# A change to a kernel

A Trainium2 kernel in raw Bass. Each change is traced through the code before it is run; then its result is given, and at the end why.

## The inputs

From the reference program:

~~~python
kernel_name = 'mk_conv_attn_hybrid_d2_conv_nhwc768_r4_7e7bc7'
~~~

The reference program's inputs, by name, type and shape:

~~~text
x: float32 [8, 32, 32, 192]
L0_conv_qkv_w: float32 [192, 576]
L0_conv_qkv_b: float32 [576]
L0_conv_proj_w: float32 [192, 192]
L0_conv_proj_b: float32 [192]
L0_conv_rel_pos_h: float32 [63, 16]
L0_conv_rel_pos_w: float32 [63, 16]
L1_attn_Wq: float32 [192, 192]
L1_attn_bq: float32 [192]
L1_attn_Wk: float32 [192, 192]
L1_attn_bk: float32 [192]
L1_attn_Wv: float32 [192, 192]
L1_attn_bv: float32 [192]
L1_ffn_W1: float32 [16, 192, 192]
L1_ffn_b1: float32 [16, 192]
L1_ffn_W2: float32 [16, 192, 192]
L1_ffn_b2: float32 [16, 192]
L1_ffn_Wg: float32 [16, 192]
L1_ffn_bg: float32 [16]
~~~

## The kernel

This version passes the check below. Parts that the changes do not touch are left out, as marked.

~~~python
from contextlib import ExitStack
import concourse.bass as bass
import numpy as np
from concourse import mybir
F32 = mybir.dt.float32
F16 = mybir.dt.float16
I32 = mybir.dt.int32
ALU = mybir.AluOpType
ACT = mybir.ActivationFunctionType
AX = mybir.AxisListType
P = 128
B, HI, WI, C = 8, 32, 32, 192
L = HI * WI
T = B * L
NH, HD = 12, 16
GH = 4
NG = NH // GH
STEPS = B * NG
CC = C // 2
KT = L // P
QH = L // 512
VW = 2 * HD
REL = HI + WI
PAIR = 2 * L
ROUNDS = T // PAIR
NCH = 3
GROUPS = 32
MAXSCALE = 64.0
E_N = 16
def make_identity(nc, pool, ident, done):
    nc.gpsimd.memset(ident[:, :], 0.0).then_inc(done, 1)
    pool.wait_ge(done, 1)
    nc.gpsimd.affine_select(out=ident[:, :], in_=ident[:, :], compare_op=ALU.not_equal, fill=1.0,
                            base=0, pattern=[[-1, P]], channel_multiplier=1).then_inc(done, 1)
def attention(nc, name, rel, scale, QK, RL, RLH, VN, OD, onehot_dram, head, early=None):
    QR = (3 if rel else 4) * HD
    R = QR + (2 * WI if rel else 0)
    RH = R + 1
    KR = RH + (8 if rel else 0)
    NA = 2 if rel else 1
    MR = 64
    BLK = QH * KT
    UNITS = GH * KT
    HALVES = 2 * UNITS
    PER_BLK = HALVES // BLK
    MAXBLK = BLK - 3
    EARLY = PER_BLK * (BLK - MAXBLK)
    ITERS = STEPS // 2
    with ExitStack() as ctx:
        def sb(n, shape, dt):
            return ctx.enter_context(nc.sbuf_tensor(f"{name}_{n}", shape, dt))
        def sem(n):
            return ctx.enter_context(nc.semaphore(f"{name}_{n}"))
# ... lines 54 to 61 left out
        KM = [head.KM, sb("kmax1", [P, 2, L], F16)]
        V = [sb(f"v{i}", [P, KT, GH, VW], F32) for i in range(2)]
        PT = sb("probs", [P, 2, GH, 512], F32)
        MX = [head.MX, sb("halfmax1", [P, UNITS, 2], F32)]
        MC, MT, ident = head.MC, head.MT, head.ident
        OT = sb("outT", [P, QH, 512], F32)
        RC = sb("recip", [P, 4 * GH, 1], F32)
        OS = sb("out", [P, QH, 4 * GH, HD], F32)
        psS = ctx.enter_context(nc.psum_tensor(f"{name}_psS", [P, 4, 512], F32))
        psR = ctx.enter_context(nc.psum_tensor(f"{name}_psR", [P, 3, 512], F32))
        psO = ctx.enter_context(nc.psum_tensor(f"{name}_psO", [P, 512], F32))
        const_done = sem("const_done")
        const_dma = sem("const_dma")
        const_km = [head.const_km, sem("const_km1")]
        loaded = [sem(f"loaded{i}") for i in range(2)]
        loadedm = [head.loadedm, sem("loadedm1")]
        relrow = [sem(f"relrow{c}") for c in range(2)]
        mrow = sem("mrow")
        scores = sem("scores")
        exped = sem("exped")
        pvdone = sem("pvdone")
        ring_full = sem("ring_full")
        ring_free = sem("ring_free")
        maxed = sem("maxed")
        otc = sem("otc")
        recips = sem("recips")
        paced = sem("paced")
        stored = [sem(f"stored{i}") for i in range(QH)]
        TERMS = ((0, 0), (0, 1), (1, 0)) if rel else ((0, 0), (0, 1), (1, 0), (1, 1))
        NLOAD = ((NA + 1) * 3 + NA * 3 + 2) if rel else 2 * 4 + 2
        NLOADM = 2 * (2 + 2 + 3) if rel else 2 * 2 * 4
        NROW = NA
        CONSTS = 16 * 2 * (11 if rel else 1)
        NREL = 6
        SCORES, PVS, HALFS = 2 * BLK, BLK, QH
        def jobs_of(u, first, last):
            after = [[] for _ in range(BLK + 1)]
            for blk in range(BLK):
                offset, j = (1, EARLY + PER_BLK * blk) if blk < MAXBLK else (2, PER_BLK * (blk - MAXBLK))
                if not (last and u + offset >= 2):
                    after[blk] += [("max", j + i, offset) for i in range(PER_BLK)]
            if not (last and u == 1):
                after[MAXBLK].insert(2, ("rows",))
            after[KT + 2].append(("back", 0, 0))
            if not (first and u == 0):
                after[2].append(("back", -1, 1))
            if last and u == 1:
                after[BLK].append(("back", 0, 1))
            return after
        FIRST = [("max", j, 0) for j in range(HALVES)] + [("rows",)] + [("max", j, 1) for j in range(EARLY)]
        PROLOGUE = len(FIRST)
        def number(first, last):
            at, out = 0, []
            for u in range(2):
                after = []
                for js in jobs_of(u, first, last):
                    after.append([(at + n, j) for n, j in enumerate(js)])
                    at += len(js)
                out.append(after)
            return out, at
        JOBS_FIRST, N_FIRST = number(True, False)
        JOBS, N_BODY = number(False, False)
        JOBS_LAST, _ = number(False, True)
        BASE0 = PROLOGUE
        BASE1 = PROLOGUE + N_FIRST
        def base_of(i):
            return BASE1 + (i - 1) * N_BODY
# ... lines 129 to 140 left out
        def max_of(j):
            r, half, p, qt = j % 2, j // 2 % 2, j // 4 % 2, j // 8
            return r, half, p, qt, r * 16 + p * 8 + qt
        block = ctx.enter_context(nc.Block())
# ... lines 145 to 163 left out
            def load_values(s, buf, part):
                x = slice(KT // 2 * part, KT // 2 * part + KT // 2)
                pool.dma_start(V[buf][:, x, :, :], VN[s][:, x, :, :]).then_inc(loaded[buf], 16)
# ... lines 167 to 207 left out
            def step(s, u, last):
                for blk in range(BLK):
                    pool.wait_ge(pvdone, s * PVS + blk + 2)
                    nc.gpsimd.sem_inc(paced, 1)
                    if not last:
                        load_maxima(s + 2, u, blk)
                    load(s + 1, 1 - u, blk)
# ... lines 215 to 220 left out
            def row_of_maxima(buf, free):
                sp.wait_ge(ring_free, free)
                for c in range(NA):
                    sp.dma_start(A[buf][c][R:R + 1, :, :].rearrange("o h (t q) -> o (h t) q", q=P), MT[:, :])\
                      .then_inc(mrow, 16)
# ... lines 226 to 231 left out
            def store(s, qh, base, n):
                sp.wait_ge(ring_free, base + n + 4)
                sp.dma_start(OD[s][:, 4 * qh:4 * qh + 4, :],
                             OS[:, qh, :, :].rearrange("p (t h) d -> p t (h d)", t=4)).then_inc(stored[qh], 16)
# ... lines 236 to 294 left out
        def _(pe):
            def job(jn, j, base, slot, free, buf, halves, rows):
                pe.wait_ge(ring_free, base + free)
                if j[0] == "max":
                    r, half, p, qt, _ = max_of(j[1])
                    b = (buf + j[2]) % 2
                    at = slice(64 * r, 64 * r + MR)
                    mm = nc.tensor.matmul(psR[:, slot, :], AM[b][half][at, p, P * qt:P * qt + P],
                                          KM[b][at, p, 512 * half:512 * half + 512], start=True, stop=True)
                elif j[0] == "rows":
                    pe.wait_ge(maxed, rows + 1)
                    mm = nc.tensor.transpose(psR[0:UNITS, slot, 0:P], MC[:, :], ident[:, :])
                else:
                    pe.wait_ge(otc, halves + QH * j[1] + j[2] + 2)
                    for qt in range(4):
                        mm = nc.tensor.transpose(psR[:, slot, P * qt:P * qt + P],
                                                 OT[:, j[2], P * qt:P * qt + P], ident[:, :])
                mm.then_inc(ring_full, 1)
            def scores_pair(buf, kt, qh, pair, n, pairs):
                pe.wait_ge(exped, pairs + n + 1)
                for j in range(2):
                    keys, queries = slice(P * kt, P * kt + P), slice(512 * qh, 512 * qh + 512)
                    h = 2 * pair + j
                    mm = nc.tensor.matmul(psS[:, (2 * n + j) % 4, :], K[buf][:, h, keys], A[buf][kt % NA][:, h, queries],
                                          start=True, stop=True)
                mm.then_inc(scores, 1)
            def pv(buf, blk, blks, halves):
                kt, qh = blk % KT, blk // KT
                pe.wait_ge(exped, 2 * (blks + blk + 1) + 2)
                if kt == 0:
                    pe.wait_ge(otc, halves + qh + 1)
                for h in range(GH):
                    mm = nc.tensor.matmul(psO[32 * h:32 * h + 32, :], V[buf][:, kt, h, :], PT[:, blk % 2, h, :],
                                          start=(kt == 0), stop=(kt == KT - 1))
                mm.then_inc(pvdone, 1)
            def step(i, u, jobs, base, first, last, slot, free):
                s = 2 * i + u
                blks, halves = s * BLK, s * QH
                pe.wait_ge(mrow, s * (16 * NROW) + 16 * NROW)
                pe.wait_ge(loaded[u], i * (16 * NLOAD) + 16 * NLOAD)
                for blk in range(BLK):
                    kt, qh = blk % KT, blk // KT
# ... lines 337 to 377 left out
        def _(act):
            head.wait_projected(act)
            nc.scalar.sem_inc(exped, 2)
            nc.scalar.sem_inc(otc, 1)
            def copy_out(s, qh, before):
                act.wait_ge(pvdone, s * PVS + KT * (qh + 1) + 2)
                if before is not None:
                    act.wait_ge(ring_free, before + 4)
                nc.scalar.copy(OT[:, qh, :], psO[:, :]).then_inc(otc, 1)
            def step(i, u, first, last, before):
                s = 2 * i + u
                for n in range(2 * BLK):
                    blk, pair = n // 2, n % 2
                    act.wait_ge(scores, s * SCORES + n + 1)
                    act.wait_ge(pvdone, s * PVS + blk + 1)
                    b0 = 2 * n % 4
                    nc.scalar.activation(PT[:, blk % 2, 2 * pair:2 * pair + 2, :], psS[:, b0:b0 + 2, :], ACT.Exp,
                                         scale=scale).then_inc(exped, 1)
                    if n == 1 and not (first and u == 0):
                        copy_out(s - 1, 1, before(u - 1, 1))
                    if n == 2 * KT + 1:
                        copy_out(s, 0, before(u, 0))
                if last and u == 1:
                    copy_out(s, 1, before(u, 1))
            def before_first(u, qh):
                if u == 0:
                    return None
                return BASE0 + back_number(JOBS_FIRST, 0, 0, 0) if qh == 0 else BASE0 + back_number(JOBS_FIRST, 1, -1, 1)
            def before_in(base, prior, prior_jobs, jobs):
                def f(u, qh):
                    if qh == 0:
                        return base + back_number(jobs, 0, 0, 0) if u == 1 else prior + back_number(prior_jobs, 1, 0, 0)
                    if u == -1:
                        return prior + back_number(prior_jobs, 1, -1, 1)
                    return base + back_number(jobs, u, -1, 1)
                return f
            for u in range(2):
                step(0, u, True, False, before_first)
            step_1 = before_in(base_of(1), BASE0, JOBS_FIRST, JOBS)
# ... lines 417 to 425 left out
        def _(dve):
            nc.vector.sem_inc(pvdone, 2)
            nc.vector.sem_inc(ring_free, 3)
            def job(jn, j, base, slot, buf, steps):
                dve.wait_ge(ring_full, base + jn + 1)
                if j[0] == "max":
                    r, half, p, qt, unit = max_of(j[1])
                    mx = MX[(buf + j[2]) % 2]
                    nc.vector.tensor_reduce(mx[:, unit, half:half + 1], psR[:, slot, :], AX.X, ALU.max)\
                        .then_inc(ring_free, 1)
                    if j[1] == HALVES - 1:
                        dve.wait_ge(ring_free, base + jn + 4)
                        nc.vector.tensor_tensor(MC[:, :], mx[:, :, 0], mx[:, :, 1], ALU.max).then_inc(maxed, 1)
                elif j[0] == "rows":
                    if steps is not None:
                        dve.wait_ge(mrow, steps * (16 * NROW) + 16 * NROW)
                    nc.vector.tensor_scalar(MT[:, :], psR[0:UNITS, slot, 0:P], -1.0 / MAXSCALE, None, ALU.mult)\
                        .then_inc(ring_free, 1)
                else:
                    qh, half = j[2], steps * QH + j[1] * QH + j[2]
                    o = psR[:, slot, :].rearrange("p (x v) -> p x v", v=VW)
                    dve.wait_ge(ring_free, base + jn + 3)
                    nc.vector.reciprocal(RC[:, :, :], o[:, :, HD:HD + 1]).then_inc(recips, 1)
                    dve.wait_ge(recips, half + 1)
                    dve.wait_ge(stored[qh], steps * 16 + (16 * j[1] + 16))
                    nc.vector.tensor_tensor(OS[:, qh, :, :], o[:, :, 0:HD], RC[:, :, :].to_broadcast([P, 4 * GH, HD]),
                                            ALU.mult).then_inc(ring_free, 1)
            for n, j in enumerate(FIRST):
                job(n, j, 0, first_slot(n), 0, None)
            def step(i, u, jobs, base, slot):
                for js in jobs[u]:
                    for jn, j in js:
                        job(jn, j, base, slot(jn), u, 2 * i + u)
            for u in range(2):
                step(0, u, JOBS_FIRST, BASE0, lambda n: first_slot(BASE0 + n))
            with dve.Fori(1, ITERS - 1) as i:
                for u in range(2):
# ... lines 463 to 468 stand in the diff
    RX = 8
    EPS = 1e-5
    with ExitStack() as ctx:
        def sb(n, shape, dt=F32):
            return ctx.enter_context(nc.sbuf_tensor(f"{name}_{n}", shape, dt))
        def ps(n, shape):
            return ctx.enter_context(nc.psum_tensor(f"{name}_{n}", shape, F32))
        def sem(n):
            return ctx.enter_context(nc.semaphore(f"{name}_{n}"))
        def stored():
            return [sb(f"half{i}", [P, NCH, PAIR], F16) for i in range(2)], sb("v", [P, NT, NH, VW])
        if not first:
            HL, VT = stored()
            X = sb("x", [P, NT, C])
        XN = sb("xnT", [CC, 2, PAIR])
        QF = sb("qk", [P, NCH, PAIR])
        if first:
            X = sb("xT", [CC, 2, PAIR])
        else:
            O = sb("attn", [P, NT, C])
            XM = sb("xm", [P, NT, C])
        WQK = sb("wqk", [CC, 2, 2 * C])
        WV = sb("wv", [CC, 2, C])
        BV2 = sb("bv", [P, 2 * C])
        if first:
            RT = sb("relT", [P, 2, 2 * HI - 1, GH])
            RTS = [sb(f"relThalf{i}", [P, 2, 2 * HI - 1, GH], F16) for i in range(2)]
# ... lines 496 to 498 left out
        SC = sb("sc", [P, NCH])
        psQ = ps("psQ", [P, 2, 512])
        psV = ps("psV", [P, 2, 512])
        psR = ps("psR", [P, 4, 512])
        PROJ = [psV[:, 0, :], psV[:, 1, :], psR[:, 0, :], psR[:, 1, :]]
# ... lines 504 to 517 left out
        if first:
# ... lines 519 to 525 left out
            HALF = sb("half", [CC, 4])
# ... lines 527 to 531 left out
            XS = range(0, HI, RX)
            BANKS = ([(g, hw, x0, 64 * g) for hw in range(2) for x0 in XS for g in range(2)] +
# ... lines 534 to 542 left out
        else:
            OTs = sb("attnT", [CC, 2, 2, P])
            WP = sb("wproj", [CC, 2, C])
# ... lines 546 to 549 left out
            HALF = sb("half", [P, NT])
            RS = sb("rstd", [P, NT])
            ident = sb("ident", [P, P])
# ... lines 553 to 596 left out
        block = ctx.enter_context(nc.Block())
        @block.sync
        def _(sp):
# ... lines 600 to 608 left out
            if first:
                sp.dma_start(G[:, :], CONST["group"]).then_inc(wload, 16)
                sp.wait_ge(preset, 3)
                for r in range(2):
                    for h in range(GH):
                        for hw in range(2):
                            row = 64 * r + HD * h
# ... lines 616 to 854 left out
        def _(dve):
# ... lines 856 to 921 left out
            def low_half(j, m, tokens=slice(0, PAIR)):
                dve.wait_ge(hi, j * NCH + m + 1)
                dve.wait_ge(qkst, j * 192 + 16)
                half = nc.vector.scalar_tensor_tensor(HL[1][:, m, tokens], QF[:, m, tokens], SC[:, m:m + 1],
# ... lines 926 to 982 left out
CM = C + 2
EMPTY = 1 << 20
def route(nc, name, early, ON, WG, BG, X3, SLOTS, TR, IXA):
    NT = PAIR // P
    EPS = 1e-5
    with ExitStack() as ctx:
        def sb(n, shape, dt=F32):
            return ctx.enter_context(nc.sbuf_tensor(f"{name}_{n}", shape, dt))
        def ps(n, shape):
            return ctx.enter_context(nc.psum_tensor(f"{name}_{n}", shape, F32))
        def sem(n):
            return ctx.enter_context(nc.semaphore(f"{name}_{n}"))
        XR = early.X
        Os = [early.O, sb("attn", [P, 2, NG, KT, GH * HD])]
        XT = sb("xT", [CC, 2, PAIR])
# ... lines 998 to 1000 left out
        HALF = sb("half", [P, NT, 1])
# ... lines 1002 to 1013 left out
        PW = sb("place", [P, NT, E_N])
# ... lines 1015 to 1018 left out
        TRI = sb("before", [P, P])
        ONE = sb("ones", [P, P])
        ident = sb("ident", [P, P])
# ... lines 1022 to 1060 left out
        NM = 4
# ... lines 1062 to 1064 left out
        block = ctx.enter_context(nc.Block())
# ... lines 1066 to 1176 left out
        def _(act):
            for r in range(ROUNDS):
                for n in range(NT // 2):
                    act.wait_ge(xtp, r * (NT // 2) + (n + 1))
                    for t in range(2):
                        a = nc.scalar.copy(XT[:, :, P * (2 * n + t):P * (2 * n + t + 1)],
                                           psT[0:CC, n % 4, 2 * P * t:2 * P * t + 2 * P]
                                           .rearrange("p (c t) -> p c t", c=2))
                    a.then_inc(xts, 1)
        @block.vector
        def _(dve):
# ... lines 1188 to 1190 left out
            def normalise(r):
                X, at = XR[:, tiles(r), :], r * NM
                dve.wait_ge(oload[r % 2], r // 2 * 96 + 96)
                for b in range(2):
                    x = X[:, KT * b:KT * b + KT, 0:C].rearrange("p t (g c) -> p t g c", g=NG)
                    ins = nc.vector.tensor_tensor(x, x, Os[r % 2][:, b].rearrange("p g t c -> p t g c"), ALU.add)
# ... lines 1197 to 1258 left out
            def step(at, ins):
                ins.then_inc(fin, 1)
                dve.wait_ge(fin, at)
# ... lines 1262 to 1283 left out
def experts(nc, name, X3, W, wl, WDONE, TLs, IXA, OUT):
# ... lines 1285 to 1288 left out
    with ExitStack() as ctx:
        def sb(n, shape, dt=F32):
            return ctx.enter_context(nc.sbuf_tensor(f"{name}_{n}", shape, dt))
        def ps(n, shape):
            return ctx.enter_context(nc.psum_tensor(f"{name}_{n}", shape, F32))
        def sem(n):
            return ctx.enter_context(nc.semaphore(f"{name}_{n}"))
# ... lines 1296 to 1298 left out
        XM = sb("xm", [P, 2, C])
        XT = sb("xmT", [CC + 1, 2, 2, P])
# ... lines 1301 to 1303 left out
        ident = sb("ident", [P, P])
# ... lines 1305 to 1312 left out
        free = sem("free")
# ... lines 1314 to 1323 left out
        block = ctx.enter_context(nc.Block())
        @block.gpsimd
        def _(pool):
# ... lines 1327 to 1340 left out
            for i in range(1):
# ... lines 1342 to 1357 left out
                nc.gpsimd.sem_inc(gate, 1)
        @block.tensor
        def _(pe):
            pe.wait_ge(made, 5)
            pe.wait_ge(wl, WDONE)
            def turn(dst, src, done):
                for c in range(2):
                    mm = nc.tensor.transpose(dst[0:CC, P * c:P * c + P], src[:, CC * c:CC * c + CC], ident[:, :])
                mm.then_inc(done, 1)
            def layer(dst, xT, w, e, done):
                for c in range(2):
                    k = CC + c
                    mm = nc.tensor.matmul(dst[:, 0:C], xT[0:k, c, :], w[0:k, c, bass.ds(e, 1), :]
                                          .rearrange("p o n -> p (o n)"), start=(c == 0), stop=(c == 1))
                mm.then_inc(done, 1)
# ... lines 1373 to 1397 left out
        def _(act):
            nc.scalar.sem_inc(xts, 2)
            nc.scalar.sem_inc(hs, 2)
            nc.scalar.sem_inc(hts, 2)
            act.wait_ge(made, 5)
            def to_sbuf(dst, src, done):
                nc.scalar.copy(dst[0:CC], src[0:CC, 0:2 * P].rearrange("p (c t) -> p c t", c=2)).then_inc(done, 1)
# ... lines 1405 to 1417 left out
                        act.wait_ge(htp, n + (m + 1))
                        act.wait_ge(yp, n + (m + 1))
                        to_sbuf(HT[:, m % 2], psG[:, m % 2, :], hts)
        @block.vector
        def _(dve):
            nc.vector.sem_inc(xtp, 2)
            nc.vector.sem_inc(hp, 2)
            nc.vector.sem_inc(yp, 2)
            nc.vector.sem_inc(ys, 2)
            for i in range(1):
                n = i * UN
                for k in range(UN + 4):
                    if k < UN:
                        q, p = k % NB, k % 2
                        dve.wait_ge(got[q], i * (16 * UN // NB) + 16 * (k // NB + 1))
                        dve.wait_ge(xtp, n + (k + 1))
                        nc.vector.tensor_scalar(XM[:, p, :], XG[:, q, 0:C], XG[:, q, C:C + 1], XG[:, q, C + 1:CM],
                                                ALU.subtract, ALU.mult).then_inc(xm, 1)
                    if k >= 4:
                        m = k - 4
                        dve.wait_ge(yp, n + (m + 1 + 2))
                        dve.wait_ge(free, n + (m + 1))
                        nc.vector.tensor_tensor(Y[:, m % NB, :], psY[:, m % 2, 0:C], XG[:, m % NB, 0:C], ALU.add)\
                            .then_inc(ys, 1)
class Head:
    def __init__(self, nc, ctx, name, rel, QK, RL, RLH, onehot):
        def sb(n, shape, dt):
            return ctx.enter_context(nc.sbuf_tensor(f"{name}_{n}", shape, dt))
# ... lines 1446 to 1459 stand in the diff
        self.LAST = 96 + (192 if rel else 0)
    def wait_projected(self, engine):
        engine.wait_ge(self.qkst, ROUNDS * 192 + 16)
# ... lines 1463 to 1484 stand in the diff
            for half in range(2):
                cols = slice(512 * half, 512 * half + 512)
                pool.dma_start(KM[at + WI:64 * r + 64, :, cols], every(onehot[16 * half:16 * half + 16, cols], 2))\
                    .then_inc(self.const_km, 16)
        pool.wait_ge(self.xst, 384 + 16)
        for r in range(2):
            at = 64 * r
            pool.dma_start(KM[at:at + HD, :, :], pair(0, 1, r)).then_inc(self.loadedm, 16)
            for half in range(2):
                am = self.AM[half]
                pool.dma_start(am[at:at + HD, :, :], pair(0, 0, r)).then_inc(self.loadedm, 16)
                pool.dma_start(am[at + HD:at + HD + WI, :, :],
                               self.RL[0, 0].rearrange("(k r p) t -> r k p t", p=2, r=2)[r]).then_inc(self.loadedm, 16)
                pool.dma_start(am[at + HD + WI:at + 64, :, :],
                               self.RLH[0].rearrange("x i (k r p) t -> i r x k (p t)", p=2, r=2)
                               [0, r, 4 * half:4 * half + 4]).then_inc(self.loadedm, 16)
class Early:
    per = 6
    XDONE = 16 * (STEPS // 2 - 1)
    WDONE = 16 * 6
    def __init__(self, nc, ctx, X2, weights):
        self.X = ctx.enter_context(nc.sbuf_tensor("f_x", [P, T // P, CM], F32))
        self.W = [ctx.enter_context(nc.sbuf_tensor(f"f_w{i}", [CC + 1, 2, E_N, C], F32)) for i in (1, 2)]
        self.O = ctx.enter_context(nc.sbuf_tensor("f_attn", [P, 2, NG, KT, GH * HD], F32))
        self.xl = ctx.enter_context(nc.semaphore("f_xl"))
        self.ol = ctx.enter_context(nc.semaphore("f_ol"))
        self.wl = ctx.enter_context(nc.semaphore("f_wl"))
        self.X2, self.given = X2, weights
    def tokens(self, sp, t0, n):
        sp.dma_start(self.X[:, bass.ds(t0, n), 0:C],
                     self.X2[bass.ds(t0 * P, n * P), :].rearrange("(t p) c -> p t c", p=P)).then_inc(self.xl, 16)
    def attn(self, sp, OD, n):
        sp.dma_start(self.O[:, n // NG, n % NG, :, :], OD[n]).then_inc(self.ol, 16)
    def weights(self, sp, i, part):
        w, (wt, bias) = self.W[i], self.given[i]
        if part < 2:
            sp.dma_start(w[0:CC, part], wt.rearrange("(c p) e n -> c p e n", p=CC)[part]).then_inc(self.wl, 16)
        else:
            sp.dma_start(w[CC:CC + 1, 1], bias.rearrange("(o e) n -> o e n", o=1)).then_inc(self.wl, 16)
def hybrid_block(nc, a, out):
    def dram(n, shape, dt=F32):
        return nc.dram_tensor(n, shape, dt, kind=DRAM_KIND).ap()
    QK1 = dram("qk1", (STEPS, 2, 2, GH * HD, L), F16)
    RL1 = dram("rel1", (STEPS, 2, P, L), F16)
    RLH1 = dram("relh1", (STEPS, KT, 2, 4 * GH, L), F16)
    VN1 = dram("v1", (STEPS, P, KT, GH, VW))
    O1 = dram("attn1", (STEPS, P, KT, GH * HD))
    X2 = dram("x2", (T, C))
    QK2 = dram("qk2", (STEPS, 2, 2, GH * HD, L), F16)
    VN2 = dram("v2", (STEPS, P, KT, GH, VW))
    O2 = dram("attn2", (STEPS, P, KT, GH * HD))
    X3 = dram("x3", (T, CM))
    SLOTS = dram("slots", (LIST, 1), I32)
    const = {"group": a["group"], "sc": a["sc1"]}
    with ExitStack() as ctx:
        head = Head(nc, ctx, "h1", True, QK1, RL1, RLH1, a["onehot"])
        project(nc, "p1", True, a["xT"], {"wqk": a["c_wqk"], "bqk": a["c_bqk"], "wv": a["c_wv"], "bv": a["c_bv"],
                                          "relT": a["relT"]}, const, QK1, VN1, head, RL=RL1, RLH=RLH1)
        attention(nc, "a1", True, 1.0, QK1, RL1, RLH1, VN1, O1, a["onehot"], head)
    const = {"group": a["group"], "sc": a["sc2"]}
    with ExitStack() as ctx:
        head = Head(nc, ctx, "h2", False, QK2, None, None, a["onehot"])
        project(nc, "p2", False, a["x"], {"wqk": a["a_wqk"], "bqk": a["a_bqk"], "wv": a["a_wv"], "bv": a["a_bv"],
                                          "proj_w": a["proj_w"], "proj_b": a["proj_b"]}, const, QK2, VN2, head,
                ON=O1, X2=X2)
# ... lines 1550 to 1556 stand in the diff
def constants():
    t = np.arange(L)
    onehot = np.zeros((REL + 2, L), np.float16)
    onehot[t // WI, t] = 1
    onehot[HI + t % WI, t] = 1
    onehot[REL] = MAXSCALE
    c = np.arange(CC)
    n = C // GROUPS
    group = ((c[:, None] // n == c[None, :] // n) / n).astype(np.float32)
    rows = np.arange(NCH)[None, :] * P + np.arange(P)[:, None]
    sc1 = np.where(rows < C, 1.0, HD ** -0.5).astype(np.float32)
    return {"onehot": onehot, "group": group, "sc1": sc1, "sc2": np.ones((P, NCH), np.float32)}
def kernel(**inputs):
    import concourse.bacc as _bacc
    from concourse.bass_utils import run_bass_kernel_spmd as _run
    i = {k: np.asarray(v) for k, v in inputs.items()}
    x = i["x"].reshape(T, C)
    qkv_w, qkv_b = i["L0_conv_qkv_w"], i["L0_conv_qkv_b"]
    given = {
        "x": x, "xT": x.T,
        "c_wqk": qkv_w[:, :2 * C], "c_bqk": qkv_b[:2 * C], "c_wv": qkv_w[:, 2 * C:], "c_bv": qkv_b[2 * C:],
        "relT": np.stack([i["L0_conv_rel_pos_h"][::-1].T, i["L0_conv_rel_pos_w"][::-1].T]),
        "proj_w": i["L0_conv_proj_w"], "proj_b": i["L0_conv_proj_b"],
        "a_wqk": np.concatenate([i["L1_attn_Wq"], i["L1_attn_Wk"]], 1),
        "a_bqk": np.concatenate([i["L1_attn_bq"], i["L1_attn_bk"]]),
        "a_wv": i["L1_attn_Wv"], "a_bv": i["L1_attn_bv"],
        "wg": i["L1_ffn_Wg"].T, "bg": i["L1_ffn_bg"],
        "w1": i["L1_ffn_W1"].transpose(2, 0, 1), "b1": i["L1_ffn_b1"],
# ... lines 1585 to 1597 left out
~~~

## The check

Each version is built for the chip and then run in the instruction-level simulator with its race detector on. The run must end, and the outputs must be finite and agree with the reference within bounds. A version can fail by a data race, a semaphore race, a deadlock, NaN or inf, wrong values, a read of memory that it has not written, or a refusal by the build. The simulator fills memory that was never written with NaN and refuses most reads of bytes that still belong to an earlier tile.

## Change 1, to the kernel above

~~~diff
--- before.py
+++ after.py
@@ -463,6 +463,369 @@
                     step(i, u, JOBS, base_of(i), slot_of)
             for u in range(2):
                 step(ITERS - 1, u, JOBS_LAST, base_of(ITERS - 1), slot_of)
+def attention_pairs(nc, name, scale, QK, VN, OD, onehot_dram, head, early):
+    TERMS = ((0, 0), (0, 1), (1, 0))
+    R = len(TERMS) * HD
+    PAIRS = GH // 2
+    BLK = QH * KT
+    UNITS = GH * KT
+    HALF = PAIRS * 2 * KT // QH
+    PER_BLK = QH * HALF // BLK
+    NEXT = 5
+    AHEAD = NEXT + HALF // PER_BLK
+    EARLY = PER_BLK * (BLK - AHEAD)
+    RING = 2
+    BANKS = 3
+    ITERS = STEPS // 2
+    with ExitStack() as ctx:
+        def sb(n, shape, dt):
+            return ctx.enter_context(nc.sbuf_tensor(f"{name}_{n}", shape, dt))
+        def sem(n):
+            return ctx.enter_context(nc.semaphore(f"{name}_{n}"))
+        A = [head.A, sb("qrows1", [P, PAIRS, L], F16)]
+        K = [head.K, sb("krows1", [P, PAIRS, L], F16)]
+        V = [sb(f"v{i}", [P, KT, GH, VW], F32) for i in range(2)]
+        PT = sb("probs", [P, 2, GH, 512], F32)
+        MX = sb("halfmax", [P, UNITS, 2], F32)
+        MC = sb("rowmax", [P, UNITS], F32)
+        MT = sb("rowmaxT", [GH, QH, 512], F16)
+        ident = sb("ident", [P, P], F32)
+        OT = sb("outT", [P, QH, 512], F32)
+        RC = sb("recip", [P, 4 * GH, 1], F32)
+        OS = sb("out", [P, QH, 4 * GH, HD], F32)
+        psR = ctx.enter_context(nc.psum_tensor(f"{name}_psR", [P, RING, 1024], F32))
+        psS = ctx.enter_context(nc.psum_tensor(f"{name}_psS", [P, BANKS, 512], F32))
+        psO = ctx.enter_context(nc.psum_tensor(f"{name}_psO", [P, 512], F32))
+        const_done = sem("const_done")
+        const_dma = sem("const_dma")
+        loaded = [head.loaded, sem("loaded1")]
+        loadedv = [sem(f"loadedv{i}") for i in range(2)]
+        mrow = sem("mrow")
+        scores = sem("scores")
+        exped = sem("exped")
+        pvdone = sem("pvdone")
+        ring_full = sem("ring_full")
+        ring_free = sem("ring_free")
+        maxed = sem("maxed")
+        otc = sem("otc")
+        recips = sem("recips")
+        paced = sem("paced")
+        stored = [sem(f"stored{i}") for i in range(QH)]
+        NLOAD = 16 * 2 * 2 * len(TERMS)
+        NROW = 16 * 2
+        SCORES, PVS = GH * BLK + QH, BLK
+        assert SCORES % BANKS == 0
+        def jobs_of(u, first, last):
+            end = last and u == 1
+            out = [[] for _ in range(BLK + 1)]
+            for blk in range(BLK):
+                if blk < NEXT:
+                    offset, j = 0, HALF + EARLY + PER_BLK * blk
+                elif blk < AHEAD:
+                    offset, j = 1, PER_BLK * (blk - NEXT)
+                else:
+                    offset, j = 1, HALF + PER_BLK * (blk - AHEAD)
+                if not (end and offset):
+                    out[blk] += [("max", j + i, offset) for i in range(PER_BLK)]
+            if not (first and u == 0):
+                out[2].append(("back", -1, 1))
+            out[KT + 2].append(("back", 0, 0))
+            if end:
+                out[BLK].append(("back", 0, 1))
+            return out
+        PROLOGUE = HALF + EARLY
+        def number(first, last):
+            at, out = 0, []
+            for u in range(2):
+                step = []
+                for jobs in jobs_of(u, first, last):
+                    step.append([(at + n, j) for n, j in enumerate(jobs)])
+                    at += len(jobs)
+                out.append(step)
+            return out, at
+        JOBS_FIRST, N_FIRST = number(True, False)
+        JOBS, N_BODY = number(False, False)
+        JOBS_LAST, _ = number(False, True)
+        BASE0 = PROLOGUE
+        BASE1 = PROLOGUE + N_FIRST
+        assert N_BODY % RING == 0
+        def base_of(i):
+            return BASE1 + (i - 1) * N_BODY
+        def number_of(jobs, u, job):
+            return next(n for a in jobs[u] for n, j in a if j == job)
+        def max_of(j):
+            qh, t, pair, kh = j // HALF, j % HALF // (2 * PAIRS), j // 2 % PAIRS, j % 2
+            return qh, t, pair, kh, GH * (qh * (KT // QH) + t) + pair
+        def place(blk, o):
+            return GH * blk + o + sum(blk > b for b in (NEXT, AHEAD))
+        def bank(m):
+            return (m + 1) % BANKS
+        block = ctx.enter_context(nc.Block())
+        @block.gpsimd
+        def _(pool):
+            def load_values(s, buf, part):
+                x = slice(KT // 2 * part, KT // 2 * part + KT // 2)
+                pool.dma_start(V[buf][:, x, :, :], VN[s][:, x, :, :]).then_inc(loadedv[buf], 16)
+            make_identity(nc, pool, ident, const_done)
+            head.load_step(pool, 1, A[1], K[1], loaded[1])
+            head.wait_projected(pool)
+            for part in range(2):
+                load_values(0, 0, part)
+            def step(s, u, first):
+                for blk in range(BLK):
+                    if blk == 0 and not first:
+                        pool.wait_ge(scores, s * SCORES + 1)
+                        nc.gpsimd.sem_inc(paced, 1)
+                        head.load_step(pool, s + 1, A[1 - u], K[1 - u], loaded[1 - u])
+                    if blk in (6, 8):
+                        pool.wait_ge(pvdone, s * PVS + blk + 2)
+                        nc.gpsimd.sem_inc(paced, 1)
+                        load_values(s + 1, 1 - u, blk // 2 - 3)
+            step(0, 0, True)
+            step(1, 1, False)
+            with pool.Fori(1, ITERS - 1) as i:
+                for u in range(2):
+                    step(2 * i + u, u, False)
+            step(STEPS - 2, 0, False)
+        @block.sync
+        def _(sp):
+            def row_of_maxima(buf, qh, unit):
+                sp.wait_ge(exped, unit + 1)
+                for r in range(2):
+                    row = 64 * r + R
+                    sp.dma_start(A[buf][row:row + 1, :, 512 * qh:512 * qh + 512], MT[PAIRS * r:PAIRS * r + PAIRS, qh, :])\
+                      .then_inc(mrow, 16)
+            def store(s, qh, base, n):
+                sp.wait_ge(ring_free, base + n + RING + 1)
+                sp.dma_start(OD[s][:, 4 * qh:4 * qh + 4, :],
+                             OS[:, qh, :, :].rearrange("p (t h) d -> p t (h d)", t=4)).then_inc(stored[qh], 16)
+            for qh in range(QH):
+                nc.sync.sem_inc(stored[qh], 16)
+            for i in range(2):
+                for r in range(2):
+                    row = 64 * r + R
+                    sp.dma_start(K[i][row:row + 1, :, :], onehot_dram[REL:REL + 1, :].rearrange("k (o t) -> k o t", o=1)
+                                 .to_broadcast([1, PAIRS, L])).then_inc(const_dma, 16)
+            head.wait_projected(sp)
+            row_of_maxima(0, 0, 0)
+            def step(i, u, jobs, base, first, last):
+                s = 2 * i + u
+                more = not (last and u == 1)
+                if u == 0 and not first:
+                    early.tokens(sp, (i - 1) * early.per, ROUNDS * PAIR // P - (ITERS - 2) * early.per if last else early.per)
+                for blk in range(BLK):
+                    if blk == NEXT + 1:
+                        row_of_maxima(u, 1, s * SCORES + place(NEXT, GH))
+                    if blk == AHEAD + 1 and more:
+                        row_of_maxima(1 - u, 0, s * SCORES + place(AHEAD, GH))
+                    if first and blk % 5 == 3:
+                        sp.wait_ge(pvdone, s * PVS + blk + 2)
+                        early.weights(sp, u, blk // 5)
+                    if last and u == 0 and blk == 6:
+                        for qh in range(QH):
+                            sp.wait_ge(stored[qh], 16 + 16 * 2 * NG)
+                    if last and u == 0 and blk in range(6, 12):
+                        sp.wait_ge(pvdone, s * PVS + blk + 2)
+                        early.attn(sp, OD, blk - 6)
+                    if blk == 4 and not (first and u == 0):
+                        store(s - 1, 1, base, number_of(jobs, u, ("back", -1, 1)))
+                    if blk == KT + 4:
+                        store(s, 0, base, number_of(jobs, u, ("back", 0, 0)))
+                if not more:
+                    store(s, 1, base, number_of(jobs, u, ("back", 0, 1)))
+            for u in range(2):
+                step(0, u, JOBS_FIRST, BASE0, True, False)
+            with sp.Fori(1, ITERS - 1) as i:
+                for u in range(2):
+                    step(i, u, JOBS, base_of(i), False, False)
+            for u in range(2):
+                step(ITERS - 1, u, JOBS_LAST, base_of(ITERS - 1), False, True)
+            for qh in range(QH):
+                sp.wait_ge(stored[qh], 16 * STEPS + 16)
+        @block.tensor
+        def _(pe):
+            def job(n, j, base, slot, buf, halves):
+                pe.wait_ge(ring_free, base + n + 1)
+                if j[0] == "max":
+                    qh, t, pair, kh, _ = max_of(j[1])
+                    b, q = (buf + j[2]) % 2, 512 * qh + P * t
+                    for r in range(2):
+                        of = slice(64 * r, 64 * r + R)
+                        mm = nc.tensor.matmul(psR[:, slot, 512 * r:512 * r + 512], A[b][of, pair, q:q + P],
+                                              K[b][of, pair, 512 * kh:512 * kh + 512], start=True, stop=True)
+                else:
+                    pe.wait_ge(otc, halves + QH * j[1] + j[2] + 2)
+                    for qt in range(4):
+                        mm = nc.tensor.transpose(psR[:, slot, P * qt:P * qt + P],
+                                                 OT[:, j[2], P * qt:P * qt + P], ident[:, :])
+                mm.then_inc(ring_full, 1)
+            def two_scores(s, buf, kt, qh, pair, m, first):
+                if not (first and m == 0):
+                    pe.wait_ge(exped, s * SCORES + m)
+                keys, queries = slice(P * kt, P * kt + P), slice(512 * qh, 512 * qh + 512)
+                for r in range(2):
+                    of = slice(64 * r, 64 * r + R + 1)
+                    nc.tensor.matmul(psS[:, bank(m + r), :], K[buf][of, pair, keys], A[buf][of, pair, queries],
+                                     start=True, stop=True).then_inc(scores, 1)
+            def row(half, m, combined, free):
+                pe.wait_ge(maxed, combined)
+                if free is not None:
+                    pe.wait_ge(exped, free)
+                for t in range(KT // QH):
+                    at = GH * (half * (KT // QH) + t)
+                    mm = nc.tensor.transpose(psS[0:GH, bank(m), P * t:P * t + P], MC[:, at:at + GH], ident[:, :])
+                mm.then_inc(scores, 1)
+            def pv(s, buf, i, blk):
+                kt, qh, halves = blk % KT, blk // KT, s * QH
+                pe.wait_ge(exped, s * SCORES + place(blk, GH - 1) + 2)
+                if blk == 0:
+                    pe.wait_ge(loadedv[buf], i * 32 + 32)
+                if kt == 0:
+                    pe.wait_ge(otc, halves + qh + 1)
+                for h in range(GH):
+                    mm = nc.tensor.matmul(psO[32 * h:32 * h + 32, :], V[buf][:, kt, h, :],
+                                          PT[:, blk % 2, 2 * (h % 2) + h // 2, :],
+                                          start=(kt == 0), stop=(kt == KT - 1))
+                mm.then_inc(pvdone, 1)
+            def step(i, u, jobs, base, first, last, shift):
+                s = 2 * i + u
+                end, start = last and u == 1, first and u == 0
+                pe.wait_ge(mrow, s * (QH * NROW) + NROW)
+                for blk in range(BLK):
+                    kt, qh = blk % KT, blk // KT
+                    if blk == NEXT and not end:
+                        pe.wait_ge(loaded[1 - u], i * NLOAD + (1 + u) * NLOAD)
+                    if blk == KT:
+                        pe.wait_ge(mrow, s * (QH * NROW) + QH * NROW)
+                    for pair in range(PAIRS):
+                        two_scores(s, u, kt, qh, pair, place(blk, 2 * pair), start)
+                        for n, j in jobs[u][blk][pair::PAIRS]:
+                            job(n, j, base, (n + shift) % RING, u, s * QH)
+                    if blk == NEXT:
+                        m = place(blk, GH)
+                        row(1, m, 2 * s + 2, s * SCORES + (m + 2 - BANKS))
+                    if blk == AHEAD and not end:
+                        m = place(blk, GH)
+                        row(0, m, 2 * s + 3, s * SCORES + (m + 2 - BANKS))
+                    if blk >= 1:
+                        pv(s, u, i, blk - 1)
+                    elif not start:
+                        pv(s - 1, 1 - u, i + u - 1, BLK - 1)
+                if end:
+                    pv(s, u, i, BLK - 1)
+                    for n, j in jobs[u][BLK]:
+                        job(n, j, base, (n + shift) % RING, u, s * QH)
+            pe.wait_ge(const_done, 2)
+            pe.wait_ge(loaded[0], NLOAD)
+            for n in range(PROLOGUE):
+                job(n, ("max", n, 0), 0, n % RING, 0, 0)
+                if n == HALF + 1:
+                    row(0, -1, 1, None)
+            pe.wait_ge(const_dma, 16 * 4)
+            for u in range(2):
+                step(0, u, JOBS_FIRST, BASE0, True, False, BASE0)
+            with pe.Fori(1, ITERS - 1) as i:
+                for u in range(2):
+                    step(i, u, JOBS, base_of(i), False, False, BASE1)
+            for u in range(2):
+                step(ITERS - 1, u, JOBS_LAST, base_of(ITERS - 1), False, True, BASE1)
+        @block.scalar
+        def _(act):
+            head.wait_projected(act)
+            nc.scalar.sem_inc(otc, 1)
+            def copy_out(s, qh, before):
+                act.wait_ge(pvdone, s * PVS + KT * (qh + 1) + 2)
+                if before is not None:
+                    act.wait_ge(ring_free, before + RING + 1)
+                nc.scalar.copy(OT[:, qh, :], psO[:, :]).then_inc(otc, 1)
+            def row(half, s, m, done):
+                act.wait_ge(scores, s * SCORES + m + 2)
+                if done is not None:
+                    act.wait_ge(mrow, done)
+                nc.scalar.activation(MT[:, half, :], psS[0:GH, bank(m), :], ACT.Copy, scale=-1.0 / MAXSCALE).then_inc(exped, 1)
+            def step(i, u, first, last, before):
+                s = 2 * i + u
+                end = last and u == 1
+                for blk in range(BLK):
+                    for o in range(GH):
+                        m = place(blk, o)
+                        act.wait_ge(scores, s * SCORES + m + 2)
+                        if o == 0:
+                            act.wait_ge(pvdone, s * PVS + blk + 1)
+                        nc.scalar.activation(PT[:, blk % 2, o, :], psS[:, bank(m), :], ACT.Exp, scale=scale)\
+                            .then_inc(exped, 1)
+                    if blk == NEXT:
+                        row(1, s, place(blk, GH), s * (QH * NROW) + NROW)
+                    if blk == AHEAD and not end:
+                        row(0, s, place(blk, GH), s * (QH * NROW) + 2 * NROW)
+                    if blk == 0 and not (first and u == 0):
+                        copy_out(s - 1, 1, before(u - 1, 1))
+                    if blk == KT:
+                        copy_out(s, 0, before(u, 0))
+                if end:
+                    copy_out(s, 1, before(u, 1))
+            def before_first(u, qh):
+                if u == 0:
+                    return None
+                return BASE0 + (number_of(JOBS_FIRST, 0, ("back", 0, 0)) if qh == 0 else
+                                number_of(JOBS_FIRST, 1, ("back", -1, 1)))
+            def before_in(base, prior, prior_jobs, jobs):
+                def f(u, qh):
+                    if qh == 0:
+                        return (base + number_of(jobs, 0, ("back", 0, 0)) if u == 1 else
+                                prior + number_of(prior_jobs, 1, ("back", 0, 0)))
+                    if u == -1:
+                        return prior + number_of(prior_jobs, 1, ("back", -1, 1))
+                    return base + number_of(jobs, u, ("back", -1, 1))
+                return f
+            row(0, 0, -1, None)
+            for u in range(2):
+                step(0, u, True, False, before_first)
+            step_1 = before_in(base_of(1), BASE0, JOBS_FIRST, JOBS)
+            for u in range(2):
+                step(1, u, False, False, step_1)
+            with act.Fori(2, ITERS - 1) as i:
+                for u in range(2):
+                    step(i, u, False, False, before_in(base_of(i), base_of(i - 1), JOBS, JOBS))
+            for u in range(2):
+                step(ITERS - 1, u, False, True,
+                     before_in(base_of(ITERS - 1), base_of(ITERS - 2), JOBS, JOBS_LAST))
+        @block.vector
+        def _(dve):
+            nc.vector.sem_inc(pvdone, 2)
+            nc.vector.sem_inc(ring_free, RING)
+            def job(n, j, base, slot, s):
+                dve.wait_ge(ring_full, base + n + 1)
+                if j[0] == "max":
+                    qh, _, _, kh, unit = max_of(j[1])
+                    nc.vector.tensor_reduce(MX[:, unit:unit + GH - 1:PAIRS, kh], psR[:, slot, :].rearrange("p (r k) -> p r k", r=2),
+                                            AX.X, ALU.max).then_inc(ring_free, 1)
+                    if j[1] % HALF == HALF - 1:
+                        dve.wait_ge(ring_free, base + n + RING + 1)
+                        of = slice(UNITS // QH * qh, UNITS // QH * qh + UNITS // QH)
+                        nc.vector.tensor_tensor(MC[:, of], MX[:, of, 0], MX[:, of, 1], ALU.max).then_inc(maxed, 1)
+                else:
+                    qh, half = j[2], s * QH + j[1] * QH + j[2]
+                    o = psR[:, slot, 0:512].rearrange("p (x v) -> p x v", v=VW)
+                    dve.wait_ge(ring_free, base + n + RING)
+                    nc.vector.reciprocal(RC[:, :, :], o[:, :, HD:HD + 1]).then_inc(recips, 1)
+                    dve.wait_ge(recips, half + 1)
+                    dve.wait_ge(stored[qh], s * 16 + (16 * j[1] + 16))
+                    nc.vector.tensor_tensor(OS[:, qh, :, :], o[:, :, 0:HD], RC[:, :, :].to_broadcast([P, 4 * GH, HD]),
+                                            ALU.mult).then_inc(ring_free, 1)
+            for n in range(PROLOGUE):
+                job(n, ("max", n, 0), 0, n % RING, None)
+            def step(i, u, jobs, base, shift):
+                for blk in jobs[u]:
+                    for n, j in blk:
+                        job(n, j, base, (n + shift) % RING, 2 * i + u)
+            for u in range(2):
+                step(0, u, JOBS_FIRST, BASE0, BASE0)
+            with dve.Fori(1, ITERS - 1) as i:
+                for u in range(2):
+                    step(i, u, JOBS, base_of(i), BASE1)
+            for u in range(2):
+                step(ITERS - 1, u, JOBS_LAST, base_of(ITERS - 1), BASE1)
 def project(nc, name, first, IN, W, CONST, QK, VN, head, RL=None, RLH=None, ON=None, X2=None):
     NT = PAIR // P
     assert NCH == 3
@@ -1446,14 +1809,19 @@
         def sem(n):
             return ctx.enter_context(nc.semaphore(f"{name}_{n}"))
         self.rel, self.QK, self.RL, self.RLH, self.onehot = rel, QK, RL, RLH, onehot
-        self.AM = [sb(f"qmax0_{h}", [P, 2, L], F16) for h in range(2)] if rel else [sb("qmax0", [P, 2, L], F16)] * 2
-        self.KM = sb("kmax0", [P, 2, L], F16)
-        self.MX = sb("halfmax0", [P, GH * KT, 2], F32)
-        self.MC = sb("rowmax", [P, GH * KT], F32)
-        self.MT = sb("rowmaxT", [GH * KT, P], F16)
-        self.ident = sb("ident", [P, P], F32)
-        self.loadedm = sem("loadedm0")
-        self.const_km = sem("const_km0")
+        if rel:
+            self.AM = [sb(f"qmax0_{h}", [P, 2, L], F16) for h in range(2)]
+            self.KM = sb("kmax0", [P, 2, L], F16)
+            self.MX = sb("halfmax0", [P, GH * KT, 2], F32)
+            self.MC = sb("rowmax", [P, GH * KT], F32)
+            self.MT = sb("rowmaxT", [GH * KT, P], F16)
+            self.ident = sb("ident", [P, P], F32)
+            self.loadedm = sem("loadedm0")
+            self.const_km = sem("const_km0")
+        else:
+            self.A = sb("qrows0", [P, 2, L], F16)
+            self.K = sb("krows0", [P, 2, L], F16)
+            self.loaded = sem("loaded0")
         self.qkst, self.vst, self.xst = sem("qkst"), sem("vst"), sem("xst")
         self.last = sem("last")
         self.XST = ROUNDS * 384 - 192 + 16 if rel else ROUNDS * 64 + 16
@@ -1463,22 +1831,24 @@
         engine.wait_ge(self.vst, (ROUNDS - 1) * 96 + 16)
         engine.wait_ge(self.xst, self.XST)
         engine.wait_ge(self.last, self.LAST)
+    def load_step(self, pool, s, A, K, done):
+        for n, (a, k) in enumerate(((0, 0), (0, 1), (1, 0))):
+            for r in range(2):
+                of = slice(64 * r + HD * n, 64 * r + HD * n + HD)
+                pool.dma_start(A[of, :, :], self.QK[s, a, 0].rearrange("(r p d) t -> r d p t", p=2, r=2)[r]).then_inc(done, 16)
+                pool.dma_start(K[of, :, :], self.QK[s, k, 1].rearrange("(r p d) t -> r d p t", p=2, r=2)[r]).then_inc(done, 16)
     def load(self, pool):
         def pair(part, kind, r):
             return self.QK[0, part, kind].rearrange("(r p d) t -> r d p t", p=2, r=2)[r]
         def every(rows, n):
             k, t = rows.shape
             return rows.rearrange("k (o t) -> k o t", o=1).to_broadcast([k, n, t])
-        KM, onehot = self.KM, self.onehot
         pool.wait_ge(self.qkst, 192 + 16)
         pool.wait_ge(self.vst, 96 + 16)
         if not self.rel:
-            for n, (a, k) in enumerate(((0, 0), (0, 1), (1, 0), (1, 1))):
-                for r in range(2):
-                    of = slice(64 * r + HD * n, 64 * r + HD * n + HD)
-                    pool.dma_start(self.AM[0][of, :, :], pair(a, 0, r)).then_inc(self.loadedm, 16)
-                    pool.dma_start(KM[of, :, :], pair(k, 1, r)).then_inc(self.loadedm, 16)
+            self.load_step(pool, 0, self.A, self.K, self.loaded)
             return
+        KM, onehot = self.KM, self.onehot
         for r in range(2):
             at = 64 * r + HD
             pool.dma_start(KM[at:at + WI, :, :], every(onehot[HI:REL, :], 2)).then_inc(self.const_km, 16)
@@ -1550,7 +1920,7 @@
         early = Early(nc, ctx, X2, ((a["w1"], a["b1"]), (a["w2"], a["b2"])))
         TR = ctx.enter_context(nc.sbuf_tensor("f_tileExpert", [1, P], I32))
         IXA = ctx.enter_context(nc.sbuf_tensor("f_slotsAll", [P, NTILE], I32))
-        attention(nc, "a2", False, 1.0 / float(np.sqrt(C)), QK2, None, None, VN2, O2, a["onehot"], head, early)
+        attention_pairs(nc, "a2", 1.0 / float(np.sqrt(C)), QK2, VN2, O2, a["onehot"], head, early)
         route(nc, "r", early, O2, a["wg"], a["bg"], X3, SLOTS, TR, IXA)
         experts(nc, "e", X3, early.W, early.wl, early.WDONE, TR, IXA, out)
 DRAM_KIND = "Internal"
~~~

### Trace

1. Hunks in order.
 - Hunk 1 adds `attention_pairs`: new buffers A/K (f16 pairs), MX, MC, MT, OT; PSUM `psR` [P,2,1024], `psS` [P,3,512], `psO` [P,512]; semaphores `ring_full`, `ring_free`, `scores`, `exped`, `mrow`, `maxed`, `otc` and others.
 - Hunk 2 makes `Head` allocate the AM/KM set if `rel`, else A, K, `loaded`.
 - Hunk 3 adds `load_step` and uses it in `load`; `KM, onehot` moves below the early return.
 - Hunk 4 calls `attention_pairs` for "a2".

2. Constants. GH=4, KT=8, QH=2, so PAIRS=2, BLK=16, UNITS=32, HALF=2*2*8/2=16, PER_BLK=2, NEXT=5, AHEAD=13, EARLY=6, R=48, SCORES=66, PROLOGUE=22. B*NG=24 steps, ITERS=12. 66%3=0. A body step has 32 max jobs and 2 backs, so N_BODY=68, even. Both asserts hold.

3. PSUM. `psR` takes 2*4 KiB = 4 banks, `psS` 3, `psO` 1: eight of eight. Each matmul output of 512 fp32 fits one bank. The two matmuls of a max job use row halves r=0 and r=1 and write `512 * r`, different banks; `two_scores` writes `bank(m + r)`, also different. The Trainium skill's PSUM page warns of row tiles writing one bank together; inside these pairs that does not happen.

4. Positions in `psS`. `place(blk,o)`: blk 0 gives 0..3, blk 5 gives 20..23 with its row at 24, blk 6 starts at 25, blk 13 has its row at 57, blk 14 starts at 58, and blk 15 ends at 65. Position p increments `scores` to s*66+p+2, counting the prologue row at -1 as 1; ACT waits `m + 2`, which matches. PE reuse: `exped >= s*66+m` before positions m and m+1 means position m-2 is consumed, and those banks held m-3 and m-2. Closed. The row's `m + 2 - BANKS` means m-3 is consumed, also right.

5. What does `exped` count? ACT starts with `nc.scalar.sem_inc(otc, 1)` only, so `exped` starts at 0. `row(0, 0, -1, None)` makes it 1; blk 0's four Exps make it 2..5; position p leaves s*66+p+2. `pv` agrees: `place(blk, GH - 1) + 2`.

6. Does SP wait for the row it copies? `sp.wait_ge(exped, unit + 1)`. For the prologue, unit=0 waits for 1, which is position -1: right. For step 0's second half, the call is `row_of_maxima(u, 1, s * SCORES + place(NEXT, GH))`, unit=24, a wait for 25. Position 23, blk 5's last Exp, already makes 25. The row's own activation, position 24, makes 26. SP is therefore released one increment early.

7. Can another line hold that DMA? Before it, at blk 3, SP waits `pvdone` for blk 2's value, far earlier; blk 4 has no store in step 0. Nothing waits for 26. ACT then runs `nc.scalar.activation(MT[:, half, :], ...)` with its own waits on `scores` and `mrow`; that `mrow` wait needs 32, from the first row's two DMAs, not from this one. So the DMA reads `MT[..., 1, :]` and ACT writes the same bytes with no edge between them. In step 0 that half has never been written, so a schedule in which the DMA goes first reads unwritten memory. The half-0 call at AHEAD has the same form: unit=57, wait 58, while the row leaves 59. Middle step s=10: unit=684, wait 685, while the row gives 686. The fault repeats in each step.

8. Ring order on PE. `for n, j in jobs[u][blk][pair::PAIRS]` splits a block's list by alternation. Block 10 has `[max, max, back]`, since `out[KT + 2].append(("back", 0, 0))` follows two maxima. In step 0, u=0, these are n=20,21,22. Pair 0 takes indices 0 and 2, pair 1 takes index 1, so PE issues 20, 22, 21. DVE goes through 20, 21, 22.

9. Is that order harmless? BASE0=22. Job 22 waits `ring_free >= 45`; job 20 freed gives 2+43=45, so it goes ahead in slot 0, and its `ring_full` increment makes 44. DVE's job 21 waits `ring_full >= 22+21+1 = 44`, met by the back job. DVE reduces `psR` slot 1, still job 19's data. PE, after the pair-1 scores, writes job 21 into slot 1 under `ring_free >= 44`, met by job 19. No wait orders this DVE read and PE write: a second race, on two PSUM banks. Block 2 repeats it from s=1, and block 10 does in every step but the last, where it has only the back job.

10. DVE operands. `MX[:, unit:unit + GH - 1:PAIRS, kh]`: unit 0 gives 0,2; unit 29 gives 29,31; shape [P,2] matches the reduce over [p,2,512]. Combine: `ring_free >= base+n+3`, the count after job n itself, so the read of MX follows its writes. `maxed`: half 0 of step 0 gives 1, j=31 in blk 4 gives 2, blk 12 gives 3; PE waits 1, 2s+2=2, 2s+3=3. Consistent.

11. Row layout. MC columns `at:at+4` hold pair+2r, the transposes put these on partitions 0..3, and `MT[2r:2r+2]` goes to row 64r+48 of A. K's row 48 holds 64 from `REL`. Rows 0..47 come from `load_step`, 12 DMAs, 192 = NLOAD. Rows 49..63 are never read, as `of` ends at R+1.

12. Loads. `loaded[1-u]` at blk 5: s=0 waits 192 on buffer 1; s=1 waits 384 on buffer 0. V: 32 per step, `i*32+32`. Reload of A[1-u] waits `scores >= s*66+1`, reached by the row at the end of the previous step's numbering, position 65, after which PE's reads of the old buffer for scores are complete. This closes.

13. Hunks 2 to 4. The names moved under `if rel` are used only by `attention` and the `rel` part of `load`; `self.A`, `self.K`, `self.loaded` have owners. `project`'s unprinted lines are not judged. SBUF total cannot be formed.

14. Weighing. Steps 6–7 come first in program order (step 0, block 5) and leave a DMA read and an ACT write of MT unordered on every schedule. Step 9 adds an unordered PSUM access at block 10. An unwritten read or NaN is possible if the MT DMA wins, but the unordered pair is present whichever goes first. The forecast is failure by a data race.

Verdict before the run: it fails with a data race (chance of passing: 4 in 100).

### Result

The version failed with a data race.

~~~text
RaceCondition: Single-core race (core 0)
READ(a2_rowmaxT) without proper synchronization with prior op WRITE(a2_rowmaxT) which is Activation instruction #1283, but this READ is only synchronized with Activation instructions through #1282. The current op is SDMA packets on HWDGE queue of SP (qSPDynamicHW) engines 0,1 (#690 on engine 0).
Prior Instruction I-12520 : ACT Activation wait:S[a2_mrow]>=32 out=[dt.float16@a2_rowmaxT_set+512:[[1024, 4], [1, 512]]] in=[dt.float32@a2_psS_set+512:[[1536, 4], [1, 512]], 0, -0.015625, 0] func=ActivationFunctionType.Copy  update:S[a2_exped]++1
Current Instruction I-10103 :  SP DMACopy wait:S[a2_exped]>=25 out=[dt.float16@h2_qrows0_set+98816:[[2048, 1], [1024, 2], [1, 512]]] in=[dt.float16@a2_rowmaxT_set+512:[[1024, 2], [1, 1], [1, 512]]] queue=qSPDynamicHW mode=Copy oob_is_err=True cce_op=AluOpType.bypass single_packet=False ant_dge_precooked=False  update:S[a2_mrow]+=16
~~~

## Trying a fix

Step 6 found it: the SP DMA's `a2_exped` wait of 25 covers Activation #1282, while the write of `a2_rowmaxT`, #1283, makes 26. Each row needs its position plus two, -1 for the prologue. Steps 8 and 9's swapped ring jobs need list order on PE as well.

~~~diff
--- before.py
+++ after.py
@@ -591,5 +591,5 @@
         def _(sp):
             def row_of_maxima(buf, qh, unit):
-                sp.wait_ge(exped, unit + 1)
+                sp.wait_ge(exped, unit + 2)
                 for r in range(2):
                     row = 64 * r + R
@@ -608,5 +608,5 @@
                                  .to_broadcast([1, PAIRS, L])).then_inc(const_dma, 16)
             head.wait_projected(sp)
-            row_of_maxima(0, 0, 0)
+            row_of_maxima(0, 0, -1)
             def step(i, u, jobs, base, first, last):
                 s = 2 * i + u
@@ -700,5 +700,5 @@
                     for pair in range(PAIRS):
                         two_scores(s, u, kt, qh, pair, place(blk, 2 * pair), start)
-                        for n, j in jobs[u][blk][pair::PAIRS]:
+                        for n, j in jobs[u][blk][pair:GH * pair + 1]:
                             job(n, j, base, (n + shift) % RING, u, s * QH)
                     if blk == NEXT:
~~~

SP now waits for 1, 26 and 59 in step 0, each the count its row activation leaves; none of those activations needs the DMA it releases, so no cycle arises. The slices `[0:1]` and `[1:5]` issue jobs 20, 21, 22 in DVE's order, and a lone back job still runs. The back job now follows the second pair of scores, whose waits do not depend on it. The remaining risk is a fault hidden in later steps or unprinted lines. Chance of passing: 88 in 100.

The patched version deadlocked.

~~~text
DeadlockException: Deadlock detected!
simulate(): machine quiescent with 43 timeline(s) still parked — deadlock:
  core 0 I-10253: parked on SemWait { wait: SyncWait { sync_type: semaphore, id: 187, ant_name: Some("a2_ring_free"), wait_mode: sem_ge_imm, wait_value: Some(818), wait_reg: None }, receive_overhead_ns: 0 }
  core 0 I-12426: parked on DeviceAcquire { device: Engine { engine: PE, component: WAIT_STAGE }, role: OTHER, parts: DeviceParts { mask: 65535, mode: 0 } }
  core 0 I-12426: parked on SemWait { wait: SyncWait { sync_type: semaphore, id: 184, ant_name: Some("a2_exped"), wait_mode: sem_ge_imm, wait_value: Some(1578), wait_reg: None }, receive_overhead_ns: 29 }
  core 0 I-12427: parked on DeviceAcquire { device: Engine { engine: PE, component: WAIT_STAGE }, role: OTHER, parts: DeviceParts { mask: 65535, mode: 0 } }
[cut]
~~~

### A second try, on top of the first

The first patch removed the `a2_rowmaxT` race; a fault it hid now shows. In the last step, s=23, the `AHEAD` row is skipped (`not end`) on PE and ACT, yet `place` still skips position 57. After blk 13 both counts stand at 1518+58. PE issues 58 and 59, making `scores` 1578; ACT consumes 58, making `exped` 1577. PE's `two_scores` at m=60 needs `a2_exped` 1578, and ACT's next wait needs `scores` 1579: neither can move. SP waits `a2_ring_free` 818, 769+46+3, for the final back job; the list is cut after that. Change 1's `place` set this off. Positions must close up after `AHEAD` in that step, for waits and banks alike, on PE, in `pv` and on ACT. A bare `sem_inc` could run ahead of unfinished engine work.

~~~diff
--- before.py
+++ after.py
@@ -557,6 +557,6 @@
             qh, t, pair, kh = j // HALF, j % HALF // (2 * PAIRS), j // 2 % PAIRS, j % 2
             return qh, t, pair, kh, GH * (qh * (KT // QH) + t) + pair
-        def place(blk, o):
-            return GH * blk + o + sum(blk > b for b in (NEXT, AHEAD))
+        def place(blk, o, end=False):
+            return GH * blk + o + (blk > NEXT) + (blk > AHEAD and not end)
         def bank(m):
             return (m + 1) % BANKS
@@ -676,7 +676,7 @@
                     mm = nc.tensor.transpose(psS[0:GH, bank(m), P * t:P * t + P], MC[:, at:at + GH], ident[:, :])
                 mm.then_inc(scores, 1)
-            def pv(s, buf, i, blk):
+            def pv(s, buf, i, blk, end=False):
                 kt, qh, halves = blk % KT, blk // KT, s * QH
-                pe.wait_ge(exped, s * SCORES + place(blk, GH - 1) + 2)
+                pe.wait_ge(exped, s * SCORES + place(blk, GH - 1, end) + 2)
                 if blk == 0:
                     pe.wait_ge(loadedv[buf], i * 32 + 32)
@@ -699,5 +699,5 @@
                         pe.wait_ge(mrow, s * (QH * NROW) + QH * NROW)
                     for pair in range(PAIRS):
-                        two_scores(s, u, kt, qh, pair, place(blk, 2 * pair), start)
+                        two_scores(s, u, kt, qh, pair, place(blk, 2 * pair, end), start)
                         for n, j in jobs[u][blk][pair:GH * pair + 1]:
                             job(n, j, base, (n + shift) % RING, u, s * QH)
@@ -709,9 +709,9 @@
                         row(0, m, 2 * s + 3, s * SCORES + (m + 2 - BANKS))
                     if blk >= 1:
-                        pv(s, u, i, blk - 1)
+                        pv(s, u, i, blk - 1, end)
                     elif not start:
                         pv(s - 1, 1 - u, i + u - 1, BLK - 1)
                 if end:
-                    pv(s, u, i, BLK - 1)
+                    pv(s, u, i, BLK - 1, end)
                     for n, j in jobs[u][BLK]:
                         job(n, j, base, (n + shift) % RING, u, s * QH)
@@ -749,5 +749,5 @@
                 for blk in range(BLK):
                     for o in range(GH):
-                        m = place(blk, o)
+                        m = place(blk, o, end)
                         act.wait_ge(scores, s * SCORES + m + 2)
                         if o == 0:
~~~

In the last step blk 14 takes positions 57 to 60 and blk 15 takes 61 to 64; each leaves its position plus two on both semaphores, and PE and ACT compute the same bank. PE before 57 waits until 55 is consumed, so both banks are free. The previous step's `pv` keeps the old count. The final back job, `recips` 48 and `stored` 384 add up. What remains is a fault in the later phases or in unprinted lines. Chance of passing: 90 in 100.

The patched version passed the check.

The patched version passed, so the last step no longer hangs and the message's race is gone; it was not run on a chip. The patch cures both faults. It gives up only the early release of the row DMAs and issuing the back job ahead of the block's second maximum. The ring slice was never run alone, and no run reported the race it removes, so that hunk rests on the recount.

## Why change 1 failed

A read of what another engine wrote has to wait for its own writer's increment, or for one that is ordered after it. That follows from the message and from the Trainium skill's architecture page, where engines synchronise only through semaphores. Before the change "a2" ran `attention`, where DVE wrote `MT` and SP waited on `ring_free` for the passed `free`; the calls are left out, so that this count covered the write is likely, not read.

The second rule is that a `wait_ge` on a numbered position holds only while every number below it has a producer. Where a step leaves a job out, the numbering has to leave it out too, on each engine that waits by it, or another instruction has to supply the increment once the work before it is finished.

A chip could be harmed by the first fault too: nothing holds the DMA behind the Copy, so it could carry unwritten bytes in step 0 and old maxima later (not run).

The trace in hindsight. The trace's forecast of a data race was right; steps 6 and 7 decided it.

Step 4's "Position p increments `scores` to s*66+p+2", "which matches", is false in the last step, where no row is issued at AHEAD and position 58 leaves s*66+59. The trace missed the hang that follows, and the first try's run showed it. Step 5's "position p leaves s*66+p+2", and the agreement with `pv` drawn from it, are false there too, from block 14 of the last step on, for the same missing row. The `end` argument to `place` in the patched version removes the mismatch.

Step 12's "reached by the row" at position 65 is false: that is block 15's last score, and the last row of a step is at 57. The wait itself is sound, since position 65 leaves the count it asks for.

The second race of steps 8 and 9 recounts correctly, though no run reported it. The patched version issues `[0:1]` and then `[1:5]`, so PE follows DVE's order.

To carry over. When a kernel counts extra jobs into a running semaphore, compute for each consumer the value the producer itself leaves, wait for no less than that, and repeat the sum for the last step, where an extra job may be absent.
